# A change to a kernel

A Trainium2 kernel in raw Bass. Each change is traced through the code before it is run; then its result is given, and at the end why.

## The inputs

The reference program's inputs, by name, type and shape:

~~~text
x: float32 [2, 512, 1024]
ctx_4096: float32 [2, 1024, 1024]
L0_xattn_x1_scale: float32 [1]
L0_xattn_x1_zp: float32 [1]
L0_xattn_x2_scale: float32 [1]
L0_xattn_x2_zp: float32 [1]
L0_ffn_gate_w: float32 [1025, 3]
L0_ffn_gate_b: float32 [3]
L0_ffn_w1: float32 [3, 1024, 1024]
L0_ffn_b1: float32 [3, 1024]
L0_ffn_w2: float32 [3, 1024, 1024]
L0_ffn_b2: float32 [3, 1024]
~~~

## The kernel

This version passes the check below. Parts that the changes do not touch are left out, as marked.

~~~python
from contextlib import ExitStack
import struct
import concourse.bass as bass
from concourse import mybir
B, S, D = 2, 512, 1024
KC = 1024
P = 128
NE = 3
TOP_K = 2
VISION = int(S * 0.3)
LN_EPS = 1e-5
OFF = 1024.0
FILL = struct.unpack("f", struct.pack("I", 0x64006400))[0]
TT = S // P
KT = D // P
H = D // 2
PAIRS = B * TOP_K
UNITS = 4
CH = 4
RAW = 8
CTXN = B * KT
ALU = mybir.AluOpType
ACT = mybir.ActivationFunctionType
AX = mybir.AxisListType
F32 = mybir.dt.float32
F32R = mybir.dt.float32r
F16 = mybir.dt.float16
U8 = mybir.dt.uint8
I32 = mybir.dt.int32
QX = 4
FILL_ORDER = {"dve": [0, 1, 2],
              "pool": [3, 4, 5, 6, 7, 8]}
CTX_ORDER = {"act": [5, 8, 10, 11, 15, 14],
             "dve": [2, 4],
             "pool": [0, 1, 3, 6, 7, 9, 12, 13]}
Q1_ORDER = {"act": [0, 1, 3, 4],
            "dve": [2, 7],
            "pool": [5, 6]}
Q1T_ORDER = {"act": [0, 1, 2, 5, 4, 7],
             "dve": [3, 6]}
H_ORDER = {"act": [],
           "dve": [],
           "pool": [0, 1, 2, 3]}
def place(order, n):
    for e, items in order.items():
        if n in items:
            return e, items.index(n) + 1
Q1T_BANK = [4, 5, 4, 5, 2, 3, 4, 4]
CONST_BANK = 7
GATE_BANK = 6
ATT_BANK = [[0, 2, 4, 6], [2, 6, 0, 2]]
COL_BANK = [6, 4]
ROW_BANK = [7, 5]
B1T_BANK = 5
HT_BANK = [[0, 0, 0, 0], [2, 4, 4, 4]]
LOGIT_BANK = 5
TURN_BANK = [0, 4]
RATIO_BANK = [1, 0]
G1_BANK = 4
X_BANK = 6
Y_BANK = 0
Z_BANK = 2
PRODUCTS = [(0, X_BANK, True, 0, 0),
# ... lines 64 to 69 left out
NP = len(PRODUCTS)
DOTS_BEFORE = [NE * (TT - 1), NE * TT, NE * (2 * TT - 1)]
SLOTS = 4
QUARTERS = 4 + NP
FIRST, OTHERS = slice(0, 1), slice(1, TT)
REGION = [0, 1, 2, 3, 0, 3, 0, 0, 1, 2, 3]
EXPERT_ACT = [ACT.Tanh, ACT.Gelu, ACT.Silu]
def build(nc, x, ctx_in, s1, z1, s2, z2, gate_w, gate_b, w1, b1, w2, b2, out):
# ... lines 78 to 83 left out
    with ExitStack() as st:
# ... lines 85 to 93 left out
        def sem(name):
            return st.enter_context(nc.semaphore(name))
# ... lines 96 to 176 left out
        ps = st.enter_context(nc.psum_tensor("ps", [P, 8, 512], F32))
# ... lines 178 to 212 left out
        x1_ready = sem("x1_ready")
# ... lines 214 to 216 left out
        hT_lo_ready = sem("hT_lo_ready")
# ... lines 218 to 220 left out
        ratio_read = sem("ratio_read")
# ... lines 222 to 224 left out
        exp_in = sem("exp_in")
# ... lines 226 to 250 left out
        SMALL = 4
        def wait_fill(eng, n):
            e, count = place(FILL_ORDER, n)
            eng.wait_ge(fill_done[e], count)
        def wait_q1T(eng, i):
            e, count = place(Q1T_ORDER, i)
            eng.wait_ge(q1T_ready[e], count)
        def wait_codes(eng, c):
            e, count = place(CTX_ORDER, c)
            eng.wait_ge(ctx_quant[e], count)
        def region(q):
            return raw[:, 2 * REGION[q]:2 * REGION[q] + 2, :].rearrange("p c (k n) -> p (c k) n", k=2)
        def raw_count(c):
            return 16 * (c // RAW + 1)
# ... lines 265 to 274 left out
            def load_x(i):
                sp.dma_start(xres[:, i, :], x_v[i]).then_inc(x_in[i], 16)
            def load_ctx(c):
                if c >= RAW:
                    wait_codes(sp, c - RAW)
                sp.dma_start(raw[:, c % RAW, :], ctx_v[c]).then_inc(raw_in[c % RAW], 16)
# ... lines 281 to 294 left out
            def load_w2(p, q, e):
                sp.wait_ge(w_lo_ready, 2 * (QUARTERS * p + q) + 2)
                block_row, half = ((0, 0), (0, 1), (1, 1), (1, 0))[q]
                load_quarter(p, q, w2_v, e * KT + 4 * block_row, half)
# ... lines 299 to 349 left out
        def _(pool):
            G = nc.gpsimd
            steps = [0]
            def then(ins):
                steps[0] += 1
                ins.then_inc(pool_step, 1)
                pool.wait_ge(pool_step, steps[0])
# ... lines 357 to 370 left out
            then(G.memset(neg_half[:], -0.5))
            def x_rstd(i, n):
                cols = slice(i, i + n)
                pool.wait_ge(x_stats_ready, i + n)
                then(G.tensor_scalar(q1_var[:, cols], mvx[:, cols, 1], LN_EPS, None, ALU.add))
                G.tensor_tensor(q1_rstd[:, cols], q1_var[:, cols], neg_half[:, 0:n], ALU.pow
                                ).then_inc(q1_rstd_ready, n)
            def h_power(i):
                col = slice(i, i + 1)
                pool.wait_ge(h_stats_ready, i + 1)
                then(G.tensor_scalar(h_var[:, col], mvh[:, col, 1], LN_EPS, None, ALU.add))
                then(G.tensor_tensor(h_rstd[:, col], h_var[:, col], neg_half[:, 0:1], ALU.pow))
            def h_offset(i):
                col = slice(i, i + 1)
                G.tensor_scalar(h_shift[:, col], mvh[:, i, 0:1], h_rstd[:, col], -1.0, ALU.mult, ALU.mult
                                ).then_inc(h_rstd_ready, 1)
            def fill(n):
                dst = q1[:, :, :] if n == 0 else ctxq[(n - 1) // 4][:, (n - 1) % 4 * 2:(n - 1) % 4 * 2 + 2, :]
                G.memset(dst.bitcast(F32), FILL).then_inc(fill_done["pool"], 1)
            def quant_ctx(c):
                pool.wait_ge(raw_in[c % RAW], raw_count(c))
                pool.wait_ge(ctx_qc_ready, 1)
                wait_fill(pool, 1 + c // 2)
                G.tensor_scalar(ctxc[c // KT][:, c % KT, :], raw[:, c % RAW, :], inv2, qp[:, 3:4],
                                ALU.mult, ALU.add).then_inc(ctx_quant["pool"], 1)
            def quant_x(i):
                pool.wait_ge(q1_scale_ready, i + 1)
                wait_fill(pool, 0)
                if i >= 2:
                    pool.wait_ge(q1T_ps, i - 1)
                G.tensor_scalar(q1c[:, i % 2, :], xres[:, i, :], q1_scale[:, i:i + 1], q1_bias[:, i:i + 1],
                                ALU.mult, ALU.add).then_inc(q1_ready["pool"], 1)
# ... lines 403 to 411 left out
            def h_tile(t):
                if t >= 2:
                    pool.wait_ge(hT_ps, t - 1)
                pool.wait_ge(h_rstd_ready, t + 1)
                G.tensor_scalar(hbuf[:, t % 2, :], xres[:, t, :], h_rstd[:, t:t + 1], h_shift[:, t:t + 1],
                                ALU.mult, ALU.add).then_inc(h_ready["pool"], 1)
            fill(3)
            fill(4)
            fill(5)
            fill(6)
            x_rstd(0, 1)
            x_rstd(1, 1)
            fill(7)
            fill(8)
            quant_ctx(0)
            quant_ctx(1)
            quant_ctx(3)
            x_rstd(2, 2)
            quant_ctx(6)
            quant_ctx(7)
            x_rstd(4, 2)
            quant_ctx(9)
            quant_x(5)
            h_power(0)
            h_offset(0)
            h_tile(0)
            quant_ctx(12)
            quant_ctx(13)
            h_power(1)
            h_offset(1)
            h_tile(1)
            h_power(2)
            h_offset(2)
            h_tile(2)
            h_power(3)
            h_offset(3)
            h_tile(3)
            x_rstd(6, 2)
            quant_x(6)
            def add_regions(into, other, done):
                for c in range(2):
                    G.dma_start(region(into)[:, 2 * c:2 * c + 2, :], region(other)[:, 2 * c:2 * c + 2, :],
                                accum_op=ALU.add).then_inc(done, 16)
            def t3_sum(p):
                for slot in (2, 3, 4, 5):
                    pool.wait_ge(raw_in[slot], 16 * (2 + 2 * p + 2))
                add_regions(8, 9, t3_in)
            def t2_sum(p):
                pool.wait_ge(t3_in, 32 * p + 32)
                pool.wait_ge(w_lo_ready, 2 * (QUARTERS * p + 4) + 2)
                add_regions(6, 8, t2_in)
            def t4_sum(p):
                pool.wait_ge(t2_in, 32 * p + 32)
                pool.wait_ge(w_lo_ready, 2 * (QUARTERS * p + 5) + 2)
                add_regions(10, 6, t4_in)
# ... lines 467 to 484 left out
        def _(act):
            def quant_ctx(c):
                act.wait_ge(raw_in[c % RAW], raw_count(c))
                act.wait_ge(ctx_qc_ready, 1)
                wait_fill(act, 1 + c // 2)
                nc.scalar.activation(ctxc[c // KT][:, c % KT, :], raw[:, c % RAW, :], ACT.Identity,
                                     bias=qp[:, 3:4], scale=inv2).then_inc(ctx_quant["act"], 1)
            def quant_x(i):
                act.wait_ge(q1_scale_ready, i + 1)
                wait_fill(act, 0)
                if i >= 2:
                    act.wait_ge(q1T_ps, i - 1)
                nc.scalar.activation(q1c[:, i % 2, :], xres[:, i, :], ACT.Identity,
                                     bias=q1_bias[:, i:i + 1], scale=q1_scale[:, i:i + 1]
                                     ).then_inc(q1_ready["act"], 1)
            def h_tile(t):
                if t >= 2:
                    act.wait_ge(hT_ps, t - 1)
                act.wait_ge(h_rstd_ready, t + 1)
                nc.scalar.activation(hbuf[:, t % 2, :], xres[:, t, :], ACT.Identity,
                                     bias=h_shift[:, t:t + 1], scale=h_rstd[:, t:t + 1]
                                     ).then_inc(h_ready["act"], 1)
            def row_term(b):
                act.wait_ge(rowsum_ps, b + 1)
                act.wait_ge(terms_ready, 1)
                if b:
                    act.wait_ge(row_term_ready, b)
                    act.wait_ge(attn_done, b * TT)
                src = ps[:, ROW_BANK[b], :]
                nc.scalar.activation(full_rows[:], src, ACT.Identity, bias=row_bias, scale=row_scale
                                     ).then_inc(row_hi, 1)
                nc.scalar.activation(term_rows[:], src, ACT.Identity, bias=row_bias, scale=row_scale
                                     ).then_inc(row_hi, 1)
            def col_term(b):
                act.wait_ge(colsum_ps, b + 1)
                act.wait_ge(terms_ready, 1)
                if b:
                    act.wait_ge(col_term_ready, b)
                    act.wait_ge(attn_done, b * TT)
                src = ps[:, COL_BANK[b], :]
                nc.scalar.activation(full_cols[:], src, ACT.Identity, bias=is_row, scale=col_scale
                                     ).then_inc(col_hi, 1)
                nc.scalar.activation(term_cols[:], src, ACT.Identity, bias=is_row, scale=col_scale
                                     ).then_inc(col_hi, 1)
            def load_q1T(i):
                act.wait_ge(q1T_ps, i + 1)
                act.wait_ge(off1_ready, 1)
                nc.scalar.activation(q1T[i // TT][:, :, i % TT * P:(i % TT + 1) * P],
                                     ps[:, Q1T_BANK[i], :].bitcast(F16).rearrange("p (k s) -> p k s", k=KT),
                                     ACT.Identity, bias=off1).then_inc(q1T_ready["act"], 1)
            def sum_h(b, t):
                i = b * TT + t
                act.wait_ge(h_rstd_ready, i + 1)
                if i:
                    act.wait_ge(abs_ready, i)
                if i == TT:
                    act.wait_ge(y2_done, 2 * NP - 2)
                junk = ps[:, Z_BANK:Z_BANK + 2, :].rearrange("p a n -> p (a n)") if b else h_junk[:]
                nc.scalar.activation(junk, xres[:, i, :], ACT.Abs,
                                     bias=h_shift[:, i:i + 1], scale=h_rstd[:, i:i + 1],
                                     accum_out=absum[:, i:i + 1]).then_inc(abs_ready, 1)
            def split_h(b, t):
                i = b * TT + t
                act.wait_ge(hT_ps, i + 1)
                if b:
                    act.wait_ge(g1_done, TOP_K * KT)
                for c in range(2):
                    nc.scalar.activation(hT_hi[:, 4 * c:4 * c + 4, t * P:(t + 1) * P],
                                         ps[:, HT_BANK[b][t] + c, :].rearrange("p (k s) -> p k s", k=4),
                                         ACT.Copy).then_inc(hT_hi_ready, 1)
            def load_bias():
                act.wait_ge(b1T_ps, 1)
                nc.scalar.activation(b1T[:], ps[:, B1T_BANK, 0:NE * KT], ACT.Copy).then_inc(b1T_ready, 1)
            def gate_logits():
                act.wait_ge(logitT_ps, 1)
                nc.scalar.activation(lgT, ps[0:8, LOGIT_BANK, 0:P], ACT.Copy).then_inc(logitT_ready, 1)
            def gate_exp(b, cols, n):
                act.wait_ge(exp_in, n)
                nc.scalar.activation(ex[:, :, cols], lg[:, :, cols], ACT.Exp).then_inc(exp_ready, 1)
            def w_hi_chunk(n, c):
                p, q = n // QUARTERS, n % QUARTERS
                if p > 0 and q < 4:
                    act.wait_ge(g2_done, 2 * NP * (p - 1) + 2 * (q + 4))
                elif p == 0 and q == 0:
                    act.wait_ge(abs_ready, TT)
                elif p == 0 and q in (2, 3):
                    act.wait_ge(attn_done, B * TT)
                elif q in (4, 5):
                    act.wait_ge(g1_done, p * KT + TT)
                elif q in (6, 7):
                    act.wait_ge(g1_done, p * KT + KT)
                elif q > 7:
                    act.wait_ge(g2_done, 2 * NP * p + 2 * (q - 7))
                if q == 6:
                    act.wait_ge(t2_in, 32 * p + 32)
                elif q == 7:
                    act.wait_ge(t1_ready, p + 1)
                elif q == 8:
                    act.wait_ge(t3_in, 32 * p + 32)
                elif q == 10:
                    act.wait_ge(t4_in, 32 * p + 32)
                else:
                    act.wait_ge(raw_in[2 * REGION[q] + c], 16 * (2 + 2 * p + (1 if q < 4 else 2)))
                nc.scalar.activation(w_hi[n % SLOTS][:, 2 * c:2 * c + 2, :], region(q)[:, 2 * c:2 * c + 2, :],
                                     ACT.Copy).then_inc(w_hi_ready, 1)
            def w_hi_quarter(n):
                for c in range(2):
                    w_hi_chunk(n, c)
            def s1_hi(p, k):
                act.wait_ge(s1_ready, TT * p + k + 1)
                nc.scalar.activation(a_hi[2][:, k, :], act_f[:, k, 2 * P:4 * P], ACT.Copy).then_inc(s1_hi_ready, 1)
# ... lines 596 to 611 left out
                for i, a in enumerate((s1, z1, s2, z2)):
                    act.dma_start(small[:, i:i + 1], a.rearrange("(a e) -> a e", a=1)).then_inc(scales_in, 16)
                act.dma_start(small[:, 4:4 + NE], gate_w[D:D + 1, :]).then_inc(small_in, 16)
                act.dma_start(small[:, 4 + NE:4 + 2 * NE], gate_b.rearrange("(a e) -> a e", a=1)
                              ).then_inc(small_in, 16)
                act.dma_start(gwn[:], gate_w[0:D, :].rearrange("(k p) e -> k (p e)", p=P)).then_inc(small_in, 16)
                act.dma_start(b1n[:], b1_v).then_inc(small_in, 16)
            nc.scalar.preload_act_table(ACT.Exp)
            quant_x(0)
            quant_x(1)
            load_q1T(0)
            load_q1T(1)
            quant_ctx(5)
            quant_x(3)
            load_q1T(2)
            col_term(0)
            row_term(0)
            quant_ctx(8)
            quant_x(4)
            quant_ctx(10)
            quant_ctx(11)
            sum_h(0, 0)
            load_q1T(5)
            split_h(0, 0)
            load_bias()
            sum_h(0, 1)
            load_q1T(4)
            split_h(0, 1)
            sum_h(0, 2)
            quant_ctx(15)
            split_h(0, 2)
            quant_ctx(14)
            sum_h(0, 3)
            split_h(0, 3)
            gate_logits()
            load_q1T(7)
            gate_exp(0, FIRST, 1)
            row_term(1)
            col_term(1)
            w_hi_chunk(0, 0)
            w_hi_chunk(0, 1)
            w_hi_chunk(1, 0)
            w_hi_chunk(1, 1)
            act.wait_ge(b1T_ready, 1)
            for p in range(PAIRS):
                b, s = p // TOP_K, p % TOP_K
                e = act.value_load(expert[0:1, p:p + 1], min_val=0, max_val=NE - 1)
                for ee in range(NE):
                    with act.If(e == ee):
                        nc.scalar.preload_act_table(EXPERT_ACT[ee])
                        for f in range(KT):
                            act.wait_ge(g1_done, p * KT + f + 1)
# ... lines 664 to 715 left out
        def _(dve):
            steps = [0]
            def then(ins):
                steps[0] += 1
                ins.then_inc(dve_step, 1)
                dve.wait_ge(dve_step, steps[0])
            V = nc.vector
            stats_order = []
            def tile_stats(i, src, mv, done):
# ... lines 725 to 731 left out
                stats_order.append((done, i + 1))
            def x_stats(i):
                dve.wait_ge(x_in[i], 16)
                tile_stats(i, xres[:, i, :], mvx, x_stats_ready)
            def h_stats(i):
                dve.wait_ge(x1_ready, i + 1)
                tile_stats(i, xres[:, i, :], mvh, h_stats_ready)
            def fill(n):
                dst = q1[:, :, :] if n == 0 else ctxq[(n - 1) // 4][:, (n - 1) % 4 * 2:(n - 1) % 4 * 2 + 2, :]
                V.memset(dst.bitcast(F32), FILL).then_inc(fill_done["dve"], 1)
            def quant_ctx(c):
                dve.wait_ge(raw_in[c % RAW], raw_count(c))
                dve.wait_ge(ctx_qc_ready, 1)
                wait_fill(dve, 1 + c // 2)
                V.tensor_scalar(ctxc[c // KT][:, c % KT, :], raw[:, c % RAW, :], inv2, qp[:, 3:4],
                                ALU.mult, ALU.add).then_inc(ctx_quant["dve"], 1)
            def quant_x(i):
                dve.wait_ge(q1_scale_ready, i + 1)
                wait_fill(dve, 0)
                if i >= 2:
                    dve.wait_ge(q1T_ps, i - 1)
                V.tensor_scalar(q1c[:, i % 2, :], xres[:, i, :], q1_scale[:, i:i + 1], q1_bias[:, i:i + 1],
                                ALU.mult, ALU.add).then_inc(q1_ready["dve"], 1)
            def h_tile(t):
                if t >= 2:
                    dve.wait_ge(hT_ps, t - 1)
                dve.wait_ge(h_rstd_ready, t + 1)
                V.tensor_scalar(hbuf[:, t % 2, :], xres[:, t, :], h_rstd[:, t:t + 1], h_shift[:, t:t + 1],
                                ALU.mult, ALU.add).then_inc(h_ready["dve"], 1)
            def load_q1T(i):
                dve.wait_ge(q1T_ps, i + 1)
                dve.wait_ge(off1_ready, 1)
                V.tensor_scalar(q1T[i // TT][:, :, i % TT * P:(i % TT + 1) * P],
                                ps[:, Q1T_BANK[i], :].bitcast(F16).rearrange("p (k s) -> p k s", k=KT),
                                off1, None, ALU.add).then_inc(q1T_ready["dve"], 1)
            def split_row_term(b):
                dve.wait_ge(row_hi, 2 * b + 2)
                V.scalar_tensor_tensor(out=term_rows[:], in0=term_rows[:].bitcast(F32), scalar=lo_sign[:, 3:4],
                                       in1=full_rows[:], op0=ALU.mult, op1=ALU.add).then_inc(row_term_ready, 1)
            def split_col_term(b):
                dve.wait_ge(col_hi, 2 * b + 2)
                V.scalar_tensor_tensor(out=term_cols[:], in0=term_cols[:].bitcast(F32), scalar=lo_sign[:, 1:2],
                                       in1=full_cols[:], op0=ALU.mult, op1=ALU.add).then_inc(col_term_ready, 1)
            def attn_add(b, t):
                i = b * TT + t
                dve.wait_ge(attn_done, i + 1)
                for c in range(2):
                    xt = xres[:, i, c * H:(c + 1) * H]
                    last = V.scalar_tensor_tensor(out=xt, in0=ps[:, ATT_BANK[b][t] + c, :], scalar=s12, in1=xt,
                                                  op0=ALU.mult, op1=ALU.add)
                last.then_inc(x1_ready, 1)
            def h_lo(b, t):
                i = b * TT + t
                for c in range(2):
                    dve.wait_ge(hT_hi_ready, 2 * i + c + 1)
                    V.tensor_tensor(hT_lo[:, 4 * c:4 * c + 4, t * P:(t + 1) * P],
                                    ps[:, HT_BANK[b][t] + c, :].rearrange("p (k s) -> p k s", k=4),
                                    hT_hi[:, 4 * c:4 * c + 4, t * P:(t + 1) * P].bitcast(F32),
                                    ALU.subtract).then_inc(hT_lo_ready, 1)
            def tokens_abs(b):
                dve.wait_ge(abs_ready, (b + 1) * TT)
                ab = absum[:, b * TT:(b + 1) * TT]
                V.tensor_tensor(vt[:, 0, :], vis_text[:, 0, :], ab, ALU.mult).then_inc(vt_ready, 1)
                V.tensor_tensor(vt[:, 1, :], vis_text[:, 1, :], ab, ALU.mult).then_inc(vt_ready, 1)
            def router_bias(b):
                dve.wait_ge(ratio_ps, b + 1)
                if b == 0:
                    dve.wait_ge(gw_ready, 1)
                V.tensor_reduce(vts[:], ps[:, RATIO_BANK[b], 0:2 * TT].rearrange("p (a t) -> p a t", a=2),
                                AX.X, ALU.add).then_inc(ratio_read, 1)
                dve.wait_ge(ratio_read, b + 1)
                then(V.tensor_scalar(ratio[:, 0:1], vts[:, 0:1], 1.0 / (VISION * D), 1e-8, ALU.mult, ALU.add))
                then(V.reciprocal(ratio[:, 1:2], ratio[:, 0:1]))
                then(V.tensor_scalar(ratio[:, 2:3], vts[:, 1:2], 1.0 / ((S - VISION) * D), ratio[:, 1:2],
                                     ALU.mult, ALU.mult))
                then(V.scalar_tensor_tensor(out=gbias[:], in0=gw_last, scalar=ratio[:, 2:3], in1=gb,
                                            op0=ALU.mult, op1=ALU.add))
# ... lines 809 to 822 left out
            def turned_scores():
                dve.wait_ge(logit_ps, 1)
                lps = ps[:, TURN_BANK[0], 0:4]
                for e in range(NE):
                    last = V.tensor_scalar(sc[:, e, FIRST], lps[:, e:e + 1], gbias[:, e:e + 1], None, ALU.add)
                then(last)
# ... lines 829 to 838 left out
            def score_steps(cols):
                top, a = sel[:, 0, cols], sel[:, 3, cols]
                then(V.tensor_tensor(a, sc[:, 0, cols], sc[:, 1, cols], ALU.max))
                then(V.tensor_tensor(top, a, sc[:, 2, cols], ALU.max))
                for e in range(NE):
                    last = V.tensor_tensor(lg[:, e, cols], sc[:, e, cols], top, ALU.subtract)
                last.then_inc(exp_in, 1)
            def rank(cols, n):
                top, low, mid, a, c = (sel[:, i, cols] for i in range(5))
# ... lines 848 to 852 left out
            def choose_experts(b):
                rank(FIRST, 2 * b + 1)
                top, low = sel[0:1, 0, FIRST], sel[0:1, 1, FIRST]
                one = lambda i: pick[0:1, i:i + 1]
                e0 = lambda e: ex[0:1, e, 0:1]
                V.tensor_tensor(one(0), e0(0), top, ALU.is_lt)
                V.tensor_tensor(one(1), e0(1), top, ALU.is_lt)
                V.tensor_tensor(one(2), e0(1), low, ALU.is_le)
                then(V.tensor_tensor(one(3), e0(2), low, ALU.is_le))
                V.scalar_tensor_tensor(out=expert[0:1, 2 * b:2 * b + 1], in0=one(1), scalar=1.0, in1=one(0),
                                       op0=ALU.add, op1=ALU.mult).then_inc(sel_ready, 1)
                V.scalar_tensor_tensor(out=one(4), in0=one(1), scalar=1.0, in1=one(0),
                                       op0=ALU.add, op1=ALU.mult)
                then(V.scalar_tensor_tensor(out=one(5), in0=one(3), scalar=2.0, in1=one(2),
                                            op0=ALU.mult, op1=ALU.max))
                then(V.tensor_tensor(one(6), one(4), one(5), ALU.add))
                V.tensor_scalar(expert[0:1, 2 * b + 1:2 * b + 2], one(6), -1.0, 3.0, ALU.mult, ALU.add
                                ).then_inc(sel_ready, 1)
# ... lines 871 to 888 left out
            def w_lo_chunk(n, c):
                dve.wait_ge(w_hi_ready, 2 * n + c + 1)
                V.tensor_tensor(w_lo[n % SLOTS][:, 2 * c:2 * c + 2, :], region(n % QUARTERS)[:, 2 * c:2 * c + 2, :],
                                w_hi[n % SLOTS][:, 2 * c:2 * c + 2, :].bitcast(F32), ALU.subtract
                                ).then_inc(w_lo_ready, 1)
            def w_lo_quarter(n):
                for c in range(2):
                    w_lo_chunk(n, c)
            def t1_sum(p):
                dve.wait_ge(t4_in, 32 * p + 32)
                dve.wait_ge(w_lo_ready, 2 * (QUARTERS * p + 6) + 2)
                V.tensor_tensor(region(7), region(6), region(9), ALU.subtract).then_inc(t1_ready, 1)
            def a_lo_block(p, f):
                V.tensor_tensor(a_lo[f // TT][:, f % TT, :], act_f[:, f, 0:2 * P],
                                a_hi[f // TT][:, f % TT, :].bitcast(F32), ALU.subtract).then_inc(a_lo_ready, 1)
            def s3_sum(p, k):
                dve.wait_ge(a_lo_ready, KT * p + k + 1)
                V.tensor_tensor(act_f[:, k, 0:2 * P], act_f[:, k, 0:2 * P], act_f[:, k, 2 * P:4 * P],
                                ALU.subtract).then_inc(s3_ready, 1)
            def s1_sum(p, k):
                dve.wait_ge(s3_ready, TT * p + k + 1)
                V.tensor_tensor(act_f[:, k, 2 * P:4 * P], act_f[:, TT + k, 2 * P:4 * P], act_f[:, k, 2 * P:4 * P],
                                ALU.subtract).then_inc(s1_ready, 1)
            def s1_lo(p, k):
                dve.wait_ge(s1_hi_ready, TT * p + k + 1)
                V.tensor_tensor(a_lo[2][:, k, :], act_f[:, k, 2 * P:4 * P], a_hi[2][:, k, :].bitcast(F32),
                                ALU.subtract).then_inc(s1_lo_ready, 1)
# ... lines 916 to 960 left out
            def x_offset():
                then(V.tensor_copy(code1[:, 0:1], qp[:, 1:2]))
                then(V.tensor_copy(mid1, code1[:, 0:1]))
                V.tensor_tensor(d1, mid1, qp[:, 1:2], ALU.subtract)
                V.tensor_scalar(off1, mid1, -1.0, -OFF, ALU.mult, ALU.add).then_inc(off1_ready, 1)
            def ctx_constants():
                V.reciprocal(inv2, qp[:, 2:3]).then_inc(ctx_qc_ready, 1)
                dve.wait_ge(ctx_qc_ready, 1)
            def q1_scales(i, n):
                cols = slice(i, i + n)
                dve.wait_ge(q1_rstd_ready, i + n)
                then(V.tensor_scalar(q1_scale[:, cols], q1_rstd[:, cols], inv1, None, ALU.mult))
                for j in range(i, i + n):
                    ins = V.scalar_tensor_tensor(out=q1_bias[:, j:j + 1], in0=mvx[:, j, 0:1],
                                                 scalar=q1_scale[:, j:j + 1], in1=qp[:, 1:2],
                                                 op0=ALU.mult, op1=ALU.subtract, reverse1=True)
                    ins.then_inc(q1_scale_ready, 1)
            def term_constants():
                dve.wait_ge(off1_ready, 1)
                dve.wait_ge(ctx_qc_ready, 1)
                dve.wait_ge(const_ready, 7)
                V.tensor_tensor(s12, qp[:, 0:1], qp[:, 2:3], ALU.mult)
                V.tensor_scalar(d2, qp[:, 3:4], -1.0, -OFF, ALU.mult, ALU.add)
                then(V.tensor_reduce(classes[:], ident[:].rearrange("p (g c) -> p c g", c=32)[:, 0:4, :],
                                     AX.X, ALU.add))
                V.tensor_reduce(pick_logit[:], ident[0:8, 0:8].rearrange("p (h e) -> p e h", h=2), AX.X, ALU.add)
                V.tensor_tensor(is_col, classes[:, 0:1], classes[:, 1:2], ALU.add)
                V.tensor_tensor(is_row, classes[:, 2:3], classes[:, 3:4], ALU.add)
                V.tensor_scalar(lo_sign[:], classes[:], -1.0, None, ALU.mult)
                then(V.tensor_scalar(kd, d1, float(KC) / 2, None, ALU.mult))
                then(V.tensor_tensor(cd, kd, d2, ALU.mult))
                V.tensor_tensor(col_scale, is_col, d1, ALU.mult)
                V.tensor_tensor(row_scale, is_row, d2, ALU.mult)
                V.scalar_tensor_tensor(out=row_bias, in0=is_row, scalar=cd, in1=is_col,
                                       op0=ALU.mult, op1=ALU.add).then_inc(terms_ready, 1)
            def gate_weights():
                dve.wait_ge(gate_ps, 1)
                dve.wait_ge(const_ready, 7)
                V.tensor_copy(gl[:], ps[:, GATE_BANK, 0:2 * NE])
                turned = ps[:, GATE_BANK, 8:8 + NE * KT].rearrange("p (e k) -> p k e", e=NE)
                then(V.tensor_copy(gw_parts[:, :, 0:NE], turned))
                V.tensor_tensor(gw_parts[:, :, 4:4 + NE], turned, gw_parts[:, :, 0:NE].bitcast(F32), ALU.subtract
                                ).then_inc(gw_ready, 1)
            fill(0)
            fill(1)
            fill(2)
            x_stats(0)
            x_stats(1)
            x_constant()
            ctx_constants()
            q1_scales(0, 1)
            q1_scales(1, 1)
            x_offset()
            term_constants()
            x_stats(2)
            quant_ctx(2)
            x_stats(3)
            quant_ctx(4)
            gate_weights()
            q1_scales(2, 2)
            quant_x(2)
            load_q1T(3)
            x_stats(4)
            x_stats(5)
            split_col_term(0)
            split_row_term(0)
            q1_scales(4, 2)
            attn_add(0, 0)
            h_stats(0)
            attn_add(0, 1)
            attn_add(0, 2)
            h_stats(1)
            attn_add(0, 3)
            h_lo(0, 0)
            h_stats(2)
            h_stats(3)
            h_lo(0, 1)
            x_stats(6)
            x_stats(7)
            h_lo(0, 2)
            q1_scales(6, 2)
            quant_x(7)
            tokens_abs(0)
            h_lo(0, 3)
            load_q1T(6)
            router_bias(0)
            turned_scores()
            score_steps(FIRST)
            choose_experts(0)
            split_row_term(1)
            split_col_term(1)
            attn_add(1, 0)
            attn_add(1, 1)
            w_lo_chunk(0, 0)
            w_lo_chunk(0, 1)
            w_lo_chunk(1, 0)
            w_lo_chunk(1, 1)
            attn_add(1, 2)
            attn_add(1, 3)
            h_stats(4)
            for p in range(PAIRS):
                q = QUARTERS * p
                for f in range(KT):
                    k = f - TT
                    dve.wait_ge(act_ready, p * KT + f + 1)
                    a_lo_block(p, f)
                    if f < TT:
                        s3_sum(p, f)
                    else:
                        s1_sum(p, k)
# ... lines 1071 to 1172 left out
        def _(pe):
            T = nc.tensor
            def transpose_q1(i):
                e, count = place(Q1_ORDER, i)
                pe.wait_ge(q1_ready[e], count)
                if i in (2, 3):
                    wait_q1T(pe, i - 2)
                elif i in (4, 5):
                    pe.wait_ge(x1_ready, 2)
                elif i == 6:
                    pe.wait_ge(x1_ready, 3)
                elif i == 7:
                    wait_q1T(pe, 6)
                bank = ps[:, Q1T_BANK[i], :].bitcast(F16)
                for k in range(KT):
                    last = T.transpose(bank[:, k * P:(k + 1) * P], q1[:, i % 2, k * P:(k + 1) * P], ident_b[:])
                last.then_inc(q1T_ps, 1)
# ... lines 1190 to 1195 left out
            def wait_attn_bank(b, t):
                if (b, t) == (0, 2):
                    for i in range(TT):
                        wait_q1T(pe, i)
                elif (b, t) == (0, 3):
                    pe.wait_ge(row_hi, 2)
                    pe.wait_ge(col_hi, 2)
                elif (b, t) == (1, 0):
                    wait_q1T(pe, TT)
                    wait_q1T(pe, TT + 1)
                elif (b, t) == (1, 1):
                    pe.wait_ge(x1_ready, 4)
                elif (b, t) == (1, 2):
                    pe.wait_ge(hT_lo_ready, 2 * TT)
                    pe.wait_ge(ratio_read, 1)
                    pe.wait_ge(exp_in, 1)
                elif (b, t) == (1, 3):
                    pe.wait_ge(x1_ready, TT + 1)
            def row_sums(b):
                for t in range(TT):
                    wait_q1T(pe, b * TT + t)
                if b:
                    pe.wait_ge(logitT_ready, 1)
                for k in range(KT):
                    for c in range(2):
                        q = 32 * (2 * c + k % 2)
                        last = T.matmul(ps[q:q + 32, ROW_BANK[b], :], ones_b[:, 0:32], q1T[b][:, k, :],
                                        start=k < 2, stop=k >= KT - 2)
                last.then_inc(rowsum_ps, 1)
            def column_sums(b, k):
                if k == 0:
                    if b:
                        wait_q1T(pe, B * TT - 1)
                    else:
                        pe.wait_ge(gw_ready, 1)
                for i in (k, k + 1):
                    wait_ctx(b, i)
                    for c in range(2):
                        q = 32 * (2 * c + i % 2)
                        last = T.matmul(ps[q:q + 32, COL_BANK[b], :], ones_b[:, 0:32],
                                        ctxq[b][:, i, c * H:(c + 1) * H], start=i < 2, stop=i >= KT - 2)
                if k == KT - 2:
                    last.then_inc(colsum_ps, 1)
            def codes_product(b, t, k):
                wait_ctx(b, k)
                if k == 0:
                    wait_q1T(pe, b * TT + t)
                    wait_attn_bank(b, t)
                for c in range(2):
                    T.matmul(ps[:, ATT_BANK[b][t] + c, :], q1T[b][:, k, t * P:(t + 1) * P],
                             ctxq[b][:, k, c * H:(c + 1) * H], start=k == 0, stop=False)
            def add_terms(b, t):
                pe.wait_ge(row_term_ready, b + 1)
                pe.wait_ge(col_term_ready, b + 1)
                for c in range(2):
                    rows = slice(64 * c, 64 * c + 64)
                    last = T.matmul(ps[:, ATT_BANK[b][t] + c, :], term_rows[rows, t * P:(t + 1) * P],
                                    term_cols[rows, :], start=False, stop=True)
                last.then_inc(attn_done, 1)
            def transpose_h(b, t):
                i = b * TT + t
                if b:
                    pe.wait_ge(h_ready["pool"], len(H_ORDER["pool"]) + t + 1)
                else:
                    e, count = place(H_ORDER, t)
                    pe.wait_ge(h_ready[e], count)
                h = b2row if b else hbuf[:, t % 2, :]
                for c in range(2):
                    if b == 0 and t >= 1:
                        pe.wait_ge(hT_lo_ready, 2 * (i - 1) + c + 1)
                    elif b == 1 and t >= 2:
                        pe.wait_ge(hT_lo_ready, 2 * (TT + 2 * t - 4) + c + 1)
                    if i == TT:
                        pe.wait_ge(abs_ready, B * TT)
                    elif i == TT + 1:
                        pe.wait_ge(act_ready, TOP_K * KT)
                    elif i > TT + 1:
                        pe.wait_ge(hT_lo_ready, 2 * i)
                    for k in range(4):
                        last = T.transpose(ps[:, HT_BANK[b][t] + c, k * P:(k + 1) * P],
                                           h[:, (4 * c + k) * P:(4 * c + k + 1) * P], ident[:])
                last.then_inc(hT_ps, 1)
            def gate_product(b, t):
                if b == 0 and t == 0:
                    pe.wait_ge(b1T_ready, 1)
                    pe.wait_ge(gw_ready, 1)
                pe.wait_ge(hT_lo_ready, 2 * (b * TT + t) + 2)
                tok = slice(t * P, (t + 1) * P)
                n = 0
                for k in range(KT):
                    for h in (hT_hi, hT_lo):
                        last = T.matmul(ps[0:8, LOGIT_BANK, tok], gw_parts[:, k, :], h[:, k, tok],
                                        start=n == 0, stop=n == 2 * KT - 1)
                        n += 1
                last.then_inc(logitT_ps, 1)
            def sum_abs(b):
                pe.wait_ge(vt_ready, 2 * b + 2)
                if b:
                    pe.wait_ge(y2_done, 2 * NP)
                else:
                    pe.wait_ge(hT_lo_ready, 2 * TT)
                T.matmul(ps[:, RATIO_BANK[b], 0:2 * TT], ones[:], vt[:].rearrange("p a t -> p (a t)"),
                         start=True, stop=True).then_inc(ratio_ps, 1)
            def gate_turn():
                pe.wait_ge(logitT_ready, 1)
                pe.wait_ge(ratio_read, 1)
                T.matmul(ps[:, TURN_BANK[0], 0:4], lgT, pick_logit[:], start=True, stop=True).then_inc(logit_ps, 1)
            def turn_gate_weights():
# ... lines 1304 to 1310 left out
            def turn_bias():
                pe.wait_ge(x1_ready, 3)
                T.transpose(ps[:, B1T_BANK, 0:NE * KT], b1n[:], ident[0:NE * KT, 0:NE * KT]).then_inc(b1T_ps, 1)
            pe.wait_ge(const_ready, 7)
            pe.wait_ge(scales_in, 16 * 4)
            T.matmul(ps[:, CONST_BANK, 0:4], ones[0:1, :], small[0:1, 0:4], start=True, stop=True
                     ).then_inc(scales_ps, 1)
            turn_gate_weights()
            transpose_q1(0)
            transpose_q1(1)
            codes_product(0, 0, 0)
            codes_product(0, 0, 1)
            codes_product(0, 0, 2)
            codes_product(0, 1, 0)
            codes_product(0, 1, 1)
            codes_product(0, 0, 3)
            codes_product(0, 1, 2)
            codes_product(0, 1, 3)
            codes_product(0, 1, 4)
            column_sums(0, 0)
            column_sums(0, 2)
            codes_product(0, 0, 4)
            column_sums(0, 4)
            codes_product(0, 0, 5)
            transpose_q1(2)
            transpose_q1(3)
            codes_product(0, 0, 6)
            codes_product(0, 1, 5)
            codes_product(0, 1, 6)
            column_sums(0, 6)
            row_sums(0)
            codes_product(0, 0, 7)
            codes_product(0, 2, 0)
            codes_product(0, 2, 1)
            codes_product(0, 2, 2)
            codes_product(0, 2, 3)
            codes_product(0, 2, 4)
            codes_product(0, 3, 0)
            add_terms(0, 0)
            codes_product(0, 3, 1)
            codes_product(0, 3, 2)
            codes_product(0, 2, 5)
            codes_product(0, 2, 6)
            codes_product(0, 2, 7)
            codes_product(0, 1, 7)
            add_terms(0, 1)
            add_terms(0, 2)
            codes_product(0, 3, 3)
            codes_product(0, 3, 4)
            codes_product(0, 3, 5)
            codes_product(0, 3, 6)
            codes_product(0, 3, 7)
            add_terms(0, 3)
            transpose_q1(4)
            transpose_q1(5)
            transpose_h(0, 0)
            turn_bias()
            codes_product(1, 1, 0)
            codes_product(1, 1, 1)
            codes_product(1, 1, 2)
            codes_product(1, 1, 3)
            codes_product(1, 1, 4)
            codes_product(1, 1, 5)
            transpose_h(0, 1)
            codes_product(1, 0, 0)
            codes_product(1, 0, 1)
            codes_product(1, 0, 2)
            gate_product(0, 0)
            codes_product(1, 0, 3)
            codes_product(1, 0, 4)
            transpose_h(0, 2)
            codes_product(1, 0, 5)
            codes_product(1, 0, 7)
            codes_product(1, 1, 7)
            transpose_h(0, 3)
            codes_product(1, 1, 6)
            transpose_q1(6)
            codes_product(1, 0, 6)
            sum_abs(0)
            transpose_q1(7)
            gate_turn()
            row_sums(1)
            column_sums(1, 0)
            column_sums(1, 2)
            column_sums(1, 4)
            column_sums(1, 6)
            codes_product(1, 2, 0)
            codes_product(1, 2, 1)
            codes_product(1, 2, 2)
            codes_product(1, 2, 3)
            codes_product(1, 2, 4)
            codes_product(1, 2, 5)
            codes_product(1, 2, 6)
            add_terms(1, 0)
            codes_product(1, 2, 7)
            add_terms(1, 1)
            add_terms(1, 2)
            codes_product(1, 3, 0)
            codes_product(1, 3, 1)
            codes_product(1, 3, 2)
            codes_product(1, 3, 3)
            codes_product(1, 3, 4)
            codes_product(1, 3, 5)
            codes_product(1, 3, 6)
            codes_product(1, 3, 7)
            add_terms(1, 3)
            def product(p, i, j):
                slot, bank, fresh, _, _ = PRODUCTS[i]
# ... lines 1419 to 1433 left out
            for p in range(PAIRS):
                for f in range(KT):
# ... lines 1436 to 1448 left out
                    if p == TOP_K and f == 0:
                        pe.wait_ge(hT_lo_ready, 2 * B * TT)
                    if f >= 2:
                        pe.wait_ge(act_ready, p * KT + f - 1)
# ... lines 1453 to 1463 left out
                for i in range(NP):
                    if i == 0 and p < len(DOTS_BEFORE):
                        pe.wait_ge(dots_done, DOTS_BEFORE[p])
                    if i == 0 and p == 0:
                        pe.wait_ge(x1_ready, TT + 2)
                    elif i == 1 and p == 0:
                        pe.wait_ge(x1_ready, TT + 3)
                    elif i == 1 and p == 1:
                        pe.wait_ge(ratio_read, B)
                    elif i == 2:
                        pe.wait_ge(late_lo_ready, 4 * p + 1)
                    elif i == 3:
                        pe.wait_ge(s1_lo_ready, TT * p + TT)
                        if p == 0:
                            pe.wait_ge(x1_ready, 2 * TT)
                        elif p == 1:
                            pe.wait_ge(hT_lo_ready, 2 * (TT + 1))
                    elif i > 3:
                        pe.wait_ge(late_lo_ready, 4 * p + i - 2)
# ... lines 1483 to 1494 left out
_INS = ["x", "ctx_4096", "L0_xattn_x1_scale", "L0_xattn_x1_zp", "L0_xattn_x2_scale", "L0_xattn_x2_zp",
        "L0_ffn_gate_w", "L0_ffn_gate_b", "L0_ffn_w1", "L0_ffn_b1", "L0_ffn_w2", "L0_ffn_b2"]
def kernel(**inputs):
# ... lines 1498 to 1503 left out
    for name in _INS:
        a = np.ascontiguousarray(inputs[name])
        arrays[f"in_{name}_dram"] = a
        args.append(nc.dram_tensor(f"in_{name}_dram", a.shape, mybir.dt.from_np(a.dtype), kind="ExternalInput").ap())
    out = nc.dram_tensor("out_0_dram", (B, S, D), F32, kind="ExternalOutput").ap()
# ... lines 1509 to 1512 left out
~~~

## The check

Each version is built for the chip and then run in the instruction-level simulator with its race detector on. The run must end, and the outputs must be finite and agree with the reference within bounds. A version can fail by a data race, a semaphore race, a deadlock, NaN or inf, wrong values, a read of memory that it has not written, or a refusal by the build. The simulator fills memory that was never written with NaN and refuses most reads of bytes that still belong to an earlier tile. The race detector takes semaphore waits and drains, with what follows from them, as order. Queue order serves between TensorE's matmuls and transposes, except in the row-tile case below; on another engine it does not order a compute instruction's write after an earlier compute instruction's read, whatever the distance. It also counts as data races, when nothing orders them, two engines on one PSUM bank and 32-partition quadrant, reads included; two matmuls from different row tiles of one tiling mode into one bank and quadrant; and two Pool instructions in which different Q7 cores both read or both write the same 16 partitions, the cores being counted from each operand's start partition. A wait on an engine's compute instruction covers its earlier compute instructions. Most reads of SBUF or PSUM bytes last written under another tensor's name are refused, padding included.

## Change 1, to the kernel above

~~~diff
--- before.py
+++ after.py
@@ -30,14 +30,14 @@
 QX = 4
 FILL_ORDER = {"dve": [0, 1, 2],
               "pool": [3, 4, 5, 6, 7, 8]}
-CTX_ORDER = {"act": [5, 8, 10, 11, 15, 14],
-             "dve": [2, 4],
-             "pool": [0, 1, 3, 6, 7, 9, 12, 13]}
+CTX_ORDER = {"act": [2, 5, 8, 10, 11, 15, 14],
+             "dve": [1, 4, 6, 7],
+             "pool": [0, 3, 9, 12, 13]}
 Q1_ORDER = {"act": [0, 1, 3, 4],
             "dve": [2, 7],
             "pool": [5, 6]}
-Q1T_ORDER = {"act": [0, 1, 2, 5, 4, 7],
-             "dve": [3, 6]}
+Q1T_ORDER = {"act": [0, 1, 3, 4, 5, 7],
+             "dve": [2, 6]}
 H_ORDER = {"act": [],
            "dve": [],
            "pool": [0, 1, 2, 3]}
@@ -48,7 +48,7 @@
 Q1T_BANK = [4, 5, 4, 5, 2, 3, 4, 4]
 CONST_BANK = 7
 GATE_BANK = 6
-ATT_BANK = [[0, 2, 4, 6], [2, 6, 0, 2]]
+ATT_BANK = [[0, 2, 4, 6], [2, 6, 2, 6]]
 COL_BANK = [6, 4]
 ROW_BANK = [7, 5]
 B1T_BANK = 5
@@ -424,30 +424,27 @@
             fill(7)
             fill(8)
             quant_ctx(0)
-            quant_ctx(1)
+            x_rstd(2, 2)
             quant_ctx(3)
-            x_rstd(2, 2)
-            quant_ctx(6)
-            quant_ctx(7)
             x_rstd(4, 2)
+            quant_x(5)
             quant_ctx(9)
-            quant_x(5)
             h_power(0)
             h_offset(0)
             h_tile(0)
+            x_rstd(6, 2)
             quant_ctx(12)
-            quant_ctx(13)
+            quant_x(6)
             h_power(1)
             h_offset(1)
             h_tile(1)
+            quant_ctx(13)
             h_power(2)
             h_offset(2)
             h_tile(2)
             h_power(3)
             h_offset(3)
             h_tile(3)
-            x_rstd(6, 2)
-            quant_x(6)
             def add_regions(into, other, done):
                 for c in range(2):
                     G.dma_start(region(into)[:, 2 * c:2 * c + 2, :], region(other)[:, 2 * c:2 * c + 2, :],
@@ -621,33 +618,34 @@
             quant_x(1)
             load_q1T(0)
             load_q1T(1)
+            quant_ctx(2)
+            quant_x(3)
+            load_q1T(3)
             quant_ctx(5)
-            quant_x(3)
-            load_q1T(2)
+            row_term(0)
             col_term(0)
-            row_term(0)
+            quant_x(4)
             quant_ctx(8)
-            quant_x(4)
             quant_ctx(10)
             quant_ctx(11)
-            sum_h(0, 0)
+            load_q1T(4)
             load_q1T(5)
             split_h(0, 0)
+            sum_h(0, 0)
             load_bias()
+            split_h(0, 1)
+            gate_logits()
+            load_q1T(7)
+            quant_ctx(15)
             sum_h(0, 1)
-            load_q1T(4)
-            split_h(0, 1)
-            sum_h(0, 2)
-            quant_ctx(15)
             split_h(0, 2)
             quant_ctx(14)
-            sum_h(0, 3)
-            split_h(0, 3)
-            gate_logits()
-            load_q1T(7)
-            gate_exp(0, FIRST, 1)
             row_term(1)
             col_term(1)
+            sum_h(0, 2)
+            split_h(0, 3)
+            sum_h(0, 3)
+            gate_exp(0, FIRST, 1)
             w_hi_chunk(0, 0)
             w_hi_chunk(0, 1)
             w_hi_chunk(1, 0)
@@ -1011,51 +1009,53 @@
             q1_scales(0, 1)
             q1_scales(1, 1)
             x_offset()
+            x_stats(2)
+            x_stats(3)
+            quant_ctx(1)
+            q1_scales(2, 2)
+            quant_x(2)
             term_constants()
-            x_stats(2)
-            quant_ctx(2)
-            x_stats(3)
+            load_q1T(2)
             quant_ctx(4)
             gate_weights()
-            q1_scales(2, 2)
-            quant_x(2)
-            load_q1T(3)
+            quant_ctx(6)
+            quant_ctx(7)
             x_stats(4)
+            split_row_term(0)
             x_stats(5)
             split_col_term(0)
-            split_row_term(0)
             q1_scales(4, 2)
             attn_add(0, 0)
             h_stats(0)
+            x_stats(6)
             attn_add(0, 1)
+            h_stats(1)
+            x_stats(7)
+            q1_scales(6, 2)
+            quant_x(7)
             attn_add(0, 2)
-            h_stats(1)
+            h_stats(2)
+            h_lo(0, 0)
             attn_add(0, 3)
-            h_lo(0, 0)
-            h_stats(2)
+            load_q1T(6)
             h_stats(3)
             h_lo(0, 1)
-            x_stats(6)
-            x_stats(7)
+            split_row_term(1)
+            split_col_term(1)
             h_lo(0, 2)
-            q1_scales(6, 2)
-            quant_x(7)
+            attn_add(1, 0)
             tokens_abs(0)
             h_lo(0, 3)
-            load_q1T(6)
+            attn_add(1, 1)
             router_bias(0)
             turned_scores()
             score_steps(FIRST)
             choose_experts(0)
-            split_row_term(1)
-            split_col_term(1)
-            attn_add(1, 0)
-            attn_add(1, 1)
+            attn_add(1, 2)
             w_lo_chunk(0, 0)
             w_lo_chunk(0, 1)
             w_lo_chunk(1, 0)
             w_lo_chunk(1, 1)
-            attn_add(1, 2)
             attn_add(1, 3)
             h_stats(4)
             for p in range(PAIRS):
@@ -1206,11 +1206,9 @@
                 elif (b, t) == (1, 1):
                     pe.wait_ge(x1_ready, 4)
                 elif (b, t) == (1, 2):
-                    pe.wait_ge(hT_lo_ready, 2 * TT)
-                    pe.wait_ge(ratio_read, 1)
-                    pe.wait_ge(exp_in, 1)
+                    pe.wait_ge(x1_ready, TT + 1)
                 elif (b, t) == (1, 3):
-                    pe.wait_ge(x1_ready, TT + 1)
+                    pe.wait_ge(x1_ready, TT + 2)
             def row_sums(b):
                 for t in range(TT):
                     wait_q1T(pe, b * TT + t)
@@ -1320,90 +1318,90 @@
             transpose_q1(1)
             codes_product(0, 0, 0)
             codes_product(0, 0, 1)
-            codes_product(0, 0, 2)
             codes_product(0, 1, 0)
             codes_product(0, 1, 1)
+            transpose_q1(2)
+            codes_product(0, 0, 2)
+            transpose_q1(3)
+            codes_product(0, 1, 2)
             codes_product(0, 0, 3)
-            codes_product(0, 1, 2)
+            codes_product(0, 0, 4)
+            column_sums(0, 0)
+            column_sums(0, 2)
+            row_sums(0)
+            codes_product(0, 0, 5)
+            column_sums(0, 4)
+            codes_product(0, 0, 6)
+            codes_product(0, 0, 7)
+            column_sums(0, 6)
             codes_product(0, 1, 3)
             codes_product(0, 1, 4)
-            column_sums(0, 0)
-            column_sums(0, 2)
-            codes_product(0, 0, 4)
-            column_sums(0, 4)
-            codes_product(0, 0, 5)
-            transpose_q1(2)
-            transpose_q1(3)
-            codes_product(0, 0, 6)
             codes_product(0, 1, 5)
             codes_product(0, 1, 6)
-            column_sums(0, 6)
-            row_sums(0)
-            codes_product(0, 0, 7)
+            codes_product(0, 1, 7)
             codes_product(0, 2, 0)
             codes_product(0, 2, 1)
+            add_terms(0, 0)
+            add_terms(0, 1)
             codes_product(0, 2, 2)
             codes_product(0, 2, 3)
             codes_product(0, 2, 4)
-            codes_product(0, 3, 0)
-            add_terms(0, 0)
-            codes_product(0, 3, 1)
-            codes_product(0, 3, 2)
             codes_product(0, 2, 5)
             codes_product(0, 2, 6)
             codes_product(0, 2, 7)
-            codes_product(0, 1, 7)
-            add_terms(0, 1)
             add_terms(0, 2)
+            codes_product(0, 3, 0)
+            codes_product(0, 3, 1)
+            codes_product(0, 3, 2)
+            transpose_q1(4)
+            transpose_q1(5)
             codes_product(0, 3, 3)
             codes_product(0, 3, 4)
             codes_product(0, 3, 5)
+            transpose_h(0, 0)
             codes_product(0, 3, 6)
             codes_product(0, 3, 7)
             add_terms(0, 3)
-            transpose_q1(4)
-            transpose_q1(5)
-            transpose_h(0, 0)
             turn_bias()
+            codes_product(1, 0, 0)
+            codes_product(1, 0, 1)
+            codes_product(1, 0, 2)
+            codes_product(1, 0, 3)
+            transpose_h(0, 1)
+            gate_product(0, 0)
             codes_product(1, 1, 0)
             codes_product(1, 1, 1)
             codes_product(1, 1, 2)
             codes_product(1, 1, 3)
+            transpose_q1(6)
+            transpose_q1(7)
+            codes_product(1, 0, 4)
+            codes_product(1, 0, 5)
+            codes_product(1, 0, 6)
+            codes_product(1, 0, 7)
+            transpose_h(0, 2)
             codes_product(1, 1, 4)
             codes_product(1, 1, 5)
-            transpose_h(0, 1)
-            codes_product(1, 0, 0)
-            codes_product(1, 0, 1)
-            codes_product(1, 0, 2)
-            gate_product(0, 0)
-            codes_product(1, 0, 3)
-            codes_product(1, 0, 4)
-            transpose_h(0, 2)
-            codes_product(1, 0, 5)
-            codes_product(1, 0, 7)
+            codes_product(1, 1, 6)
             codes_product(1, 1, 7)
-            transpose_h(0, 3)
-            codes_product(1, 1, 6)
-            transpose_q1(6)
-            codes_product(1, 0, 6)
-            sum_abs(0)
-            transpose_q1(7)
-            gate_turn()
             row_sums(1)
             column_sums(1, 0)
             column_sums(1, 2)
             column_sums(1, 4)
             column_sums(1, 6)
+            transpose_h(0, 3)
+            add_terms(1, 0)
+            add_terms(1, 1)
             codes_product(1, 2, 0)
             codes_product(1, 2, 1)
             codes_product(1, 2, 2)
             codes_product(1, 2, 3)
+            sum_abs(0)
             codes_product(1, 2, 4)
             codes_product(1, 2, 5)
             codes_product(1, 2, 6)
-            add_terms(1, 0)
             codes_product(1, 2, 7)
-            add_terms(1, 1)
+            gate_turn()
             add_terms(1, 2)
             codes_product(1, 3, 0)
             codes_product(1, 3, 1)
~~~

### Trace

1. The diff, hunk by hunk.
 - Order tables: `CTX_ORDER` moves chunks 1, 2, 6, 7 between engines. `Q1T_ORDER` gives tile 2 to dve and tile 3 to act. These set the `ctx_quant` and `q1T_ready` counts.
 - `ATT_BANK[1]` goes from [2, 6, 0, 2] to [2, 6, 2, 6].
 - Pool calls: `x_rstd`, `quant_x`, `quant_ctx` and the h tiles are reordered.
 - Act calls: `quant_ctx`, `load_q1T`, `sum_h`, `split_h`, the terms and `gate_exp` are reordered.
 - Dve calls: stats, codes, terms, `attn_add`, `h_lo` and `load_q1T` are reordered.
 - `wait_attn_bank`: (1, 2) now waits `x1_ready` at `TT + 1`, and (1, 3) at `TT + 2`.
 - PE calls: products, sums and transposes are reordered.

2. Do the tables match the call order? Act issues quant_ctx 2, 5, 8, 10, 11, 15, 14, as listed. Dve issues 1, 4, 6, 7 and Pool 0, 3, 9, 12, 13. Q1T on act is 0, 1, 3, 4, 5, 7, and on dve 2, 6. Q1 is act 0, 1, 3, 4; dve 2, 7; pool 5, 6. Every `place` count agrees with its issue position.

3. Does the opening run through?
 - PE needs chunks 0 (pool) and 1 (dve) before `transpose_q1(2)`. Dve reaches `quant_ctx(1)` after x_stats 2 and 3, which need only `x_in`.
 - `q1_scales(2, 2)` waits `q1_rstd_ready` 4. Pool's `x_rstd(2, 2)` follows `quant_ctx(0)` and waits `x_stats_ready` 4, already issued by dve.
 - `quant_x(2)` waits `q1T_ps` 1, and act's `quant_x(3)` waits 2; both transposes come earlier. `load_q1T(2)` on dve waits `q1T_ps` 3, which needs q1 tile 2 from dve itself, issued before it. This closes.

4. Do the batch 0 terms close? `row_sums(0)` on bank 7 follows `column_sums(0, 0)`, which waits `gw_ready`; dve's `gate_weights()` follows the reading of the constants. Act runs `row_term(0)` and then `col_term(0)`. The latter needs `column_sums(0, 6)`, so chunks 5 (act, before `row_term(0)`) and 6, 7 (dve, before `split_row_term(0)`). `codes_product(0, 3, 0)` on banks 6 and 7 waits `row_hi` 2 and `col_hi` 2. No cycle here.

5. Tiles 4 to 7 of q1. PE's `transpose_q1(4)` waits `x1_ready` 2, from dve's `attn_add(0, 1)` after `add_terms(0, 1)`. Dve's `q1_scales(6, 2)` waits Pool's `x_rstd(6, 2)`, which follows `h_tile(0)`; that needs only `h_stats(0)`, already issued by dve. Dve's `quant_x(7)` waits `q1T_ps` 6, which is `transpose_q1(5)`; its q1 tile is Pool's `quant_x(5)`, placed before `h_power(0)`. These are met.

6. Up to `transpose_q1(7)`. `transpose_h(0, 1)` needs `h_tile(1)`, behind `quant_ctx(12)` and `quant_x(6)`; the latter waits `q1_scale_ready` 7 and `q1T_ps` 5, both met. It also waits `hT_lo_ready` 2 from `h_lo(0, 0)`, which dve issues before `attn_add(0, 3)`. `gate_product(0, 0)` waits `b1T_ready`; act reaches `load_bias()` after `split_h(0, 0)` and `sum_h(0, 0)`. `codes_product(1, 1, 0)` waits `x1_ready` 4, and `transpose_q1(6)` waits 3. Dve's `load_q1T(6)` follows `attn_add(0, 3)`, so `transpose_q1(7)` can go. Bank 4 is free of its earlier reader, `attn_add(0, 2)`, through `x1_ready` 3.

7. Next on PE the new order is `codes_product(1, 0, 4)`, (1, 0, 5), (1, 0, 6), (1, 0, 7), and then `transpose_h(0, 2)`. Batch 1 step k uses `ctxq[b][:, k, ...]`, that is chunk KT + k: chunks 12, 13, 14, 15. Who writes each, and when?
 - 12 is Pool, before `h_tile(1)`. 13 is Pool, straight after `h_tile(1)`.
 - 15 is act, after `load_q1T(7)` and before `sum_h(0, 1)`.
 - 14 is act count 7. In the new act order the calls are `load_q1T(7)`, `quant_ctx(15)`, `sum_h(0, 1)`, `split_h(0, 2)`, `quant_ctx(14)`.

8. So chunk 14 stands behind `split_h(0, 2)`. That function begins `act.wait_ge(hT_ps, i + 1)` with i = 2, hence `hT_ps` 3. `hT_ps` is raised only by `last.then_inc(hT_ps, 1)` in `transpose_h`, once per tile. Before PE reaches `codes_product(1, 0, 6)`, only (0, 0) and (0, 1) have been issued, so it stands at 2. The third increment is `transpose_h(0, 2)`, two calls after `codes_product(1, 0, 6)` on the same PE stream.

9. Does PE truly stop at `codes_product(1, 0, 6)`? Its first line is `wait_ctx(b, k)`, whose body is left out. What it must order is the read of `ctxq[1][:, 6, :]`, whose bytes get their codes only in `quant_ctx(14)`. `wait_codes` would ask `ctx_quant["act"]` for 7, and before `split_h(0, 2)` act has issued only 6 quantisations (2, 5, 8, 10, 11, 15). If the helper waits for the chunk, as its name and argument say, act waits for PE's third h transpose and PE waits for act's seventh chunk.

10. Was this order safe in the kernel above? There PE had `transpose_h(0, 2)` before (1, 0, 5), and (1, 0, 6) came after `transpose_h(0, 3)` and `transpose_q1(6)`. Act's `split_h(0, 2)` could therefore finish before chunk 14 was asked for. The move of (1, 0, 6) ahead of `transpose_h(0, 2)`, with `quant_ctx(14)` still after `split_h(0, 2)`, is what closes the loop.

11. Can another engine break it? Pool and dve raise neither `ctx_quant["act"]` nor `hT_ps`. Pool's `h_tile(2)` waits `hT_ps` 1, so the data for `transpose_h(0, 2)` can be ready, but PE never issues it. Instruction streams wait in program order; the Trainium skill's overview gives each engine its own stream and program counter, with semaphores as the only link. No schedule avoids it.

12. Remaining places.
 - (1, 2) on banks 2 and 3 waits `x1_ready` 5, which is `attn_add(1, 0)`, their last reader. (1, 3) on banks 6 and 7 waits 6, which is `attn_add(1, 1)`. Both match the new `ATT_BANK`.
 - The first expert product on `X_BANK` 6 waits only `x1_ready` `TT + 2`, while `attn_add(1, 3)` now reads bank 6 later, at 8. Dve issues `attn_add(1, 3)` before any `a_lo_block`, so a wait on `a_lo_ready` would cover this. Left open, and it lies beyond the stop.
 - `sum_abs(0)` and `gate_turn()` also lie beyond the stop.

13. Weighing: the cycle of steps 7 to 9 is met on every schedule, long before the open bank question of step 12. Its one unseen link is the body of `wait_ctx`; without a wait there, the same read would be unordered instead. The forecast is that the run stops with PE at `codes_product(1, 0, 6)` and act at `split_h(0, 2)`.

Verdict before the run: it deadlocks (chance of passing: 3 in 100).

### Result

The version deadlocked.

~~~text
DeadlockException: Deadlock detected!
simulate(): machine quiescent with 27 timeline(s) still parked — deadlock:
  core 0 I-162: parked on SemWait { wait: SyncWait { sync_type: semaphore, id: 171, ant_name: Some("sel_ready"), wait_mode: sem_ge_imm, wait_value: Some(1), wait_reg: None }, receive_overhead_ns: 0 }
  core 0 I-2038: parked on SemWait { wait: SyncWait { sync_type: semaphore, id: 151, ant_name: Some("row_hi"), wait_mode: sem_ge_imm, wait_value: Some(4), wait_reg: None }, receive_overhead_ns: 7 }
  core 0 I-3298: parked on SemWait { wait: SyncWait { sync_type: semaphore, id: 133, ant_name: Some("ctx_quant_act"), wait_mode: sem_ge_imm, wait_value: Some(7), wait_reg: None }, receive_overhead_ns: 29 }
[cut]
~~~

## Trying a fix

Steps 7 to 10 of the trace found this fault. The printed wait for `ctx_quant_act` at 7 fits PE asking for chunk 14, and `row_hi` at 4 is `split_row_term(1)` on dve, a victim. The cut message hides act's `hT_ps` wait. Swapping act's two calls keeps the new PE order.

~~~diff
--- before.py
+++ after.py
@@ -639,6 +639,6 @@
             quant_ctx(15)
             sum_h(0, 1)
+            quant_ctx(14)
             split_h(0, 2)
-            quant_ctx(14)
             row_term(1)
             col_term(1)
~~~

Act can now raise its seventh `ctx_quant` before it waits for `hT_ps` 3, so PE passes (1, 0, 6) and issues `transpose_h(0, 2)`. Chunk 14 still follows 15, so the counts in `CTX_ORDER` hold. Its raw slot needs only chunk 6 from dve. The remaining risk is the first product on bank 6, which waits `x1_ready` 6 while `attn_add(1, 3)` gives 8; a left-out wait on dve's later work likely covers it. Chance of passing: 83 in 100.

The patched version passed the check.

The run confirms that swapping act's two calls cures the deadlock; the patched version was not run on a chip. It adds no wait and keeps the new PE order. In return, `split_h(0, 2)` now stands behind chunk 14's load and codes.

The forecast guessed at a left-out line for bank 6.

## Why change 1 failed

Each engine has its own instruction stream, and the streams are joined only by semaphores, as the Trainium skill's overview says. A count that one stream waits for must therefore not stand behind a wait for a later instruction of that same stream. Before the change `transpose_h(0, 2)` preceded `codes_product(1, 1, 6)`, the first product on chunk 14. The skill's page on hangs lists unsatisfiable waits as a cause, so a chip would hang too.

The trace in hindsight. The forecast was right, by the real cause. Steps 7 and 8 decided it, and recounting the calls gives the same values.

Step 9 rested on the left-out `wait_ctx`; the message's wait value supports it.

Step 12 is false in "waits only `x1_ready` `TT + 2`": with i = 0 and p = 0 the printed code also waits `dots_done` at `DOTS_BEFORE[0]`, 3 * 3 = 9. Its open question, `attn_add(1, 3)` reading bank 6 against the first product, concerns lines that the patch leaves alone. The patched version passed, so the check found the pair ordered there.

To carry over. When calls are reordered, take each count that one stream waits for and list the waits ahead of the instruction that raises it. If one of those needs, directly or through other streams, a later instruction of the waiting stream, the streams are deadlocked.
